# One graph-network layer with per-edge-type mean aggregation and typed linear maps

A Trainium2 kernel in raw Bass, and a series of changes to it. Each change is traced through the code, then its result is given.

The kernel normalises the node features, splits them into two float16 halves, stores them in `h_table`, and then works through edge tiles in pairs. For each pair the Pool queue gathers source rows into slots of `G`, the vector engine builds one-hot windows in `oh`, and `sums` multiplies the two into one of four PSUM banks, which `add` folds into the ring buffer `S`. In every eighth pair one tile is fetched by matmul instead and copied into `G` by `act_fetch` on the scalar engine. Finished 128-node blocks are scaled by reciprocal counts, multiplied by the weights, passed through the maximum with zero and added to `x`. Counting semaphores order the engines: `landed` for gathers, `oh_ready` for one-hots, `pair_mm` for matmuls, `s_add` for ring updates and `fetched` for the copied tile.

## The inputs

The reference program's inputs, by name, type and shape:

~~~text
x: float32 [3125, 128]
src: int32 [50000]
dst: int32 [50000]
edge_type_16: int32 [50000]
node_type_8: int32 [3125]
L0_gnn_W_edge: float32 [16, 128, 128]
L0_gnn_b_edge: float32 [16, 128]
L0_gnn_W_node: float32 [8, 128, 128]
L0_gnn_b_node: float32 [8, 128]
~~~

## The kernel

This version passes the check below. Parts that the changes do not touch are left out, as marked.

~~~python
import concourse.bass as bass
from concourse import mybir
from contextlib import ExitStack
F32, F16, I32 = mybir.dt.float32, mybir.dt.float16, mybir.dt.int32
ALU = mybir.AluOpType
ACT = mybir.ActivationFunctionType
AX = mybir.AxisListType
def gnn_layer(nc, x, src, dst, etype, ntype, w_edge, b_edge, w_node, b_node, out):
    N, D = x.shape
    E = src.shape[0]
    R = w_edge.shape[0]
    K = w_node.shape[0]
    P = 128
    NB = (N + P - 1) // P
    SEG = 8
    NLAST = N - (NB - 1) * P
    NT = (E + P - 1) // P
    NTF = E // P
    ELAST = E - NTF * P
    CH = (NT + P - 1) // P
    TC = CH * P
    PAIRS = (NT + 1) // 2
    W = 24
    W0 = 14
    RING = 4 * P
    PPB = 8
    LATE = 3
    NEAR = 2
    BODY = 4 * PPB
    ITERS = (PAIRS - LATE) // BODY
    assert PAIRS - LATE - ITERS * BODY == 1 and NB == 4 * ITERS + 1 and R * W <= 512
    AHEAD = 128
    TURN = 8
    H_SCALE = 4096.0
    MID = NB * P // 2
    assert MID <= 2048
    FETCH_PARTS = ((0, 9), (9, 17), (17, NB))
    assert 2 * (LATE + ITERS * BODY) <= NTF
    PADTYPE = 64
    PER = BODY + 2
    QUADS = (NT + 3) // 4
    WQ = 44
    CB = 7
    CA = 5
    CITERS = QUADS // (2 * CB)
    assert CITERS * 2 * CB == QUADS and 2 * QUADS == PAIRS and CB * WQ <= 512
    CN = NB * P + WQ
    RCW = NB * R * P // P
    h_table = nc.dram_tensor("h_table", (NB * P, 2 * D), F16, kind="Internal").ap()
    cnt_table = nc.dram_tensor("cnt_table", (NB, R, P), F32, kind="Internal").ap()
    rc_table = nc.dram_tensor("rc_table", (NB, R, P), F32, kind="Internal").ap()
    ctx = ExitStack()
    with ctx:
        def sb(name, shape, dt):
            return ctx.enter_context(nc.sbuf_tensor(name, shape, dt))
        def ps(name, shape, dt=F32):
            return ctx.enter_context(nc.psum_tensor(name, shape, dt))
        def sem(name):
            return ctx.enter_context(nc.semaphore(name))
# ... lines 60 to 65 left out
        MROWS = 3 * CH + 1
        meta_i = union_b[:, 0:MROWS * P].bitcast(I32).rearrange("p (c e) -> p c e", e=P)
        meta_f = union_b[:, MROWS * P:2 * MROWS * P].rearrange("p (c e) -> p c e", e=P)
        cnt_q = [union_b[0:R, 0:CN], union_a[0:R, 0:CN]]
# ... lines 70 to 76 left out
        vv = sb("vv", [P, 3, NB], F32)
        src_t = sb("src_t", [P, TC], I32)
        union_d = sb("union_d", [P, 3 * TC + QUADS], F32)
        dst_t = union_d[:, 0:TC]
# ... lines 81 to 83 left out
        rel = union_d[:, 2 * TC:3 * TC]
        seg = sb("seg", [P, TC], F32)
        relq = sb("relq", [P, 4 * QUADS], F16)
        et16 = sb("et16", [P, 4 * QUADS], F16)
        nviol = sb("nviol", [P, 2], F32)
        base_i = sb("base_i", [1, TC // 2], I32)
        ring_i = sb("ring_i", [1, TC // 2], I32)
        quad_i = sb("quad_i", [1, QUADS], I32)
        flag = sb("flag", [1, 1], I32)
        pair16 = sb("pair16", [P, PAIRS], F32)
        iota = sb("iota", [P, R * P + 1], F16)
        iota_w = iota[:, 0:R * W]
        iota1 = iota[:, 1:R * P + 1]
        id32 = sb("id32", [P, P], F32)
        id16 = sb("id16", [P, P], F16)
        ones = sb("ones", [P, P], F32)
        kcol = sb("kcol", [P, 1], F32)
        wmask = sb("wmask", [P, NB, K], F32)
        w_all = sb("w_all", [P, R + K, D], F32)
        bias = sb("bias", [P, D], F32)
        bsel = sb("bsel", [P, NB * P], F32)
        S = sb("S", [P, R, RING + W], F32)
        G = sb("G", [P, 2 * (BODY + LATE), 2 * D], F16)
        src_s = sb("src_s", [P, 1], I32)
        oh = sb("oh", [P, 4, 2, R * W], F16)
        union_c = sb("union_c", [P, 8 * CB * (R + WQ)], F16)
        tcnt = union_c[:, 0:8 * CB * R].rearrange("p (q t c) -> p q t c", q=2, t=R)
        ncnt = union_c[:, 8 * CB * R:].rearrange("p (q n c) -> p q n c", q=2, n=WQ)
        count_of = oh[:, :, :, :].rearrange("p o a c -> p (o a c)")[:, 0:WQ * 4 * CB].rearrange(
            "p (n c) -> p n c", n=WQ)
        assert NB * P <= 8 * CB * (R + WQ)
        fetch = union_c[:, 0:NB * P].rearrange("p (b e) -> p b e", e=P)
        src_row = sb("src_row", [P, 2, P], I32)
        src_r16 = sb("src_r16", [P, 2, P], F16)
        node_col = sb("node_col", [P, NB], F32)
        node_of = union_d.bitcast(F16)[:, 0:NB * P].rearrange("p (b e) -> p b e", e=P)
        dg = sb("dg", [P, 2, K, P], F16)
        hN = sb("hN", [P, 2, K, P], F32)
        viol = hN[:, :, :, :].rearrange("p q k n -> p (q k n)")
        bs = sb("bs", [64, 2, P], F32)
        os_ = sb("os", [P, 2, D], F32)
        nt_row = G[:, :, :].rearrange("p s d -> p (s d)").bitcast(I32)[:, 0:NB * P]
        goh = G[:, 8:8 + R * P // (2 * D), :].rearrange("p s d -> p (s d)")
        grc = sb("grc", [R, P], F32)
# ... lines 128 to 133 left out
        acc = [ps(f"acc{q}", [P, 512]) for q in range(4)]
        misc = ps("misc", [P, 512])
        node_ps = ps("node_ps", [P, K, P])
        out_ps = ps("out_ps", [P, P])
# ... lines 138 to 161 left out
        seg_ready = sem("seg_ready")
        viol_ready = sem("viol_ready")
        viol_sum = sem("viol_sum")
        flag_ready = sem("flag_ready")
        zeroed_s = sem("zeroed_s")
        mask_ready = sem("mask_ready")
        cvec = sem("cvec")
        c_oh = sem("c_oh")
        c_mm = sem("c_mm")
        c_out = sem("c_out")
        c_out_v = sem("c_out_v")
        rc_ready = sem("rc_ready")
        rc_stored = sem("rc_stored")
        issuing = sem("issuing")
        landed = [sem(f"landed{m}") for m in range(TURN)]
        oh_ready = sem("oh_ready")
        pair_mm = sem("pair_mm")
        s_add = sem("s_add")
        rc_in = [sem("rc_in0"), sem("rc_in1")]
        scaled = sem("scaled")
        zeroed = sem("zeroed")
        dg_ready = sem("dg_ready")
        node_mm = sem("node_mm")
        hn_ready = sem("hn_ready")
        out_mm = sem("out_mm")
        fin = sem("fin")
        os_free = sem("os_free")
        row_in = [sem("row_in0"), sem("row_in1")]
        row_used = sem("row_used")
        count_set = sem("count_set")
        fetch_oh = sem("fetch_oh")
# ... lines 193 to 203 left out
        FLAG_MAX = 1 << 20
        def sp_load_rc(sp, b, p):
            sp.wait_ge(scaled, b + 1)
            sp.dma_start(rcb[:, p, :, :].rearrange("p t n -> p (t n)"),
                         rc_table[bass.ds(b, 1)].rearrange("o t n -> o (t n)").to_broadcast([P, R * P])
                         ).then_inc(rc_in[p], 16)
        def sp_load_row(sp, b, p):
            sp.wait_ge(row_used, b + 1)
            tile = 2 * (LATE + PPB * b + PPB - 1) + 1
            sp.dma_start(src_row[:, p, :],
                         src[bass.ds(tile * P, P)].rearrange("(o e) -> o e", o=1).to_broadcast([P, P])
                         ).then_inc(row_in[p], 16)
        def dve_fetch(dve, b, p, use, part):
            if part == 0:
                dve.wait_ge(row_in[p], (use + 1) * 16)
                nc.vector.tensor_scalar(src_r16[:, p, :], src_row[:, p, :], float(-MID), None,
                                        ALU.add).then_inc(row_used, 1)
                dve.wait_ge(fetch_mm, b + 1)
                dve.wait_ge(row_used, b + 3)
            first, end = FETCH_PARTS[part]
            nc.vector.tensor_tensor(fetch[:, first:end, :],
                                    src_r16[:, p:p + 1, :].to_broadcast([P, end - first, P]),
                                    node_of[:, first:end, :], ALU.is_equal).then_inc(fetch_oh, 1)
        def pe_fetch(pe, b, part):
            pe.wait_ge(fetch_oh, 3 * b + part + 1)
            if part == 0:
                pe.wait_ge(fetched, b + 1)
            for k in range(*FETCH_PARTS[part]):
                last = nc.tensor.matmul(misc[:, 0:2 * D], fetch[:, k, :], hh[:, k, :],
                                        start=(k == 0), stop=(k == NB - 1))
            if part == 2:
                last.then_inc(fetch_mm, 1)
        def act_fetch(act, b):
            act.wait_ge(fetch_mm, b + 2)
            nc.scalar.activation(G[:, 2 * slot_of(LATE + PPB * b + PPB - 1) + 1, :], misc[:, 0:2 * D],
                                 ACT.Copy).then_inc(fetched, 1)
        def sp_store(sp, b, p, use, rows=P):
            sp.wait_ge(fin, b + 3)
            sp.dma_start(out[bass.ds(b * P, rows), :], os_[0:rows, p, :]).then_inc(stored[p], 16)
            sp.wait_ge(stored[p], (use + 1) * 16)
            sp.sem_inc(os_free, 1)
        def act_node(act, b, p):
            act.wait_ge(node_mm, b + 1)
            for k in range(K):
                last = nc.scalar.activation(dg[:, p, k, :], id16[:, :], ACT.Copy,
                                            scale=wmask[:, bass.ds(b, 1), k])
            last.then_inc(dg_ready, 1)
        def act_node_out(act, b, p):
            act.wait_ge(node_mm, b + 3)
            act.wait_ge(out_mm, b + 1)
            nc.scalar.activation(bs[0:40, p, :], bsel[0:40, bass.ds(b * P, P)], ACT.Copy)
            nc.scalar.activation(hN[:, p, :, :], node_ps[:, :, :], ACT.Copy,
                                 scale=1.0 / H_SCALE).then_inc(hn_ready, 1)
        def act_zero(act, b, r):
            act.wait_ge(scaled, b + 3)
            nc.scalar.activation(S[:, :, r * P:(r + 1) * P], zeros3, ACT.Copy).then_inc(zeroed, 1)
        def pe_node(pe, b, p):
            pe.wait_ge(dg_ready, b + 1)
            pe.wait_ge(hn_ready, b + 1)
            for half in range(2):
                kk = slice(half * K // 2, (half + 1) * K // 2)
                for part in range(2):
                    last = nc.tensor.matmul(node_ps[:, kk, :],
                                            hh[:, bass.ds(b, 1), part * D:(part + 1) * D].rearrange("p o d -> p (o d)"),
                                            dg[:, p, kk, :], start=(part == 0), stop=(part == 1))
            last.then_inc(node_mm, 1)
        def pe_out_node(pe, b, p, into=None, rows=P):
            into = out_ps if into is None else into
            pe.wait_ge(hn_ready, b + 2)
            if into is out_ps:
                pe.wait_ge(fin, b + 2)
            for k in range(K):
                nc.tensor.matmul(into[0:rows, 0:D], hN[:, p, k, 0:rows], w_all[:, R + k, :],
                                 start=(k == 0), stop=False)
            nc.tensor.matmul(into[0:rows, 0:D], bs[0:40, p, 0:rows], bias[0:40, :], start=False, stop=False)
        def pe_out_edge(pe, b, p, half, into=None, rows=P):
            into = out_ps if into is None else into
            if half == 0:
                pe.wait_ge(scaled, b + 3)
            for t in range(half * R // 2, (half + 1) * R // 2):
                last = nc.tensor.matmul(into[0:rows, 0:D], Sn[:, p, t, 0:rows], w_all[:, t, :],
                                        start=False, stop=(t == R - 1))
            if half == 1:
                last.then_inc(out_mm, 1)
        def pe_out(pe, b, p):
            pe_out_node(pe, b, p)
            pe_out_edge(pe, b, p, 0)
            pe_out_edge(pe, b, p, 1)
        def dve_scale(dve, b, p, r, use, rows=P):
            dve.wait_ge(rc_in[p], (use + 1) * 16)
            dve.wait_ge(out_mm, b + 1)
            if rows == P:
                dve.wait_ge(zeroed, b + 1)
            nc.vector.tensor_tensor(Sn[:, p, :, 0:rows], S[:, :, r * P:r * P + rows], rcb[:, p, :, 0:rows],
                                    ALU.mult).then_inc(scaled, 1)
        def dve_finish(dve, b, p, result=None, rows=P):
            result = out_ps if result is None else result
            dve.wait_ge(out_mm, b + 3)
            dve.wait_ge(os_free, b + 1)
            nc.vector.scalar_tensor_tensor(os_[0:rows, p, :], result[0:rows, 0:D], 0.0,
                                           xs[0:rows, bass.ds(b, 1), :].rearrange("p o d -> p (o d)"),
                                           ALU.max, ALU.add).then_inc(fin, 1)
        def windows(row, c0, n, engine):
            got = []
            for v in range(0, n, 4):
                m = min(4, n - v)
                got += nc.values_load_multi_w_load_instructions(
                    row[0:1, bass.ds(c0 + v, m)], engines=[engine], min_val=0,
                    max_val=(RING - 1 if row is ring_i else N - 1),
                    skip_runtime_bounds_check_because="dst is a node; the path's test bounds it")[1]
            return got
        def slot_of(pair):
            return (pair + BODY) % (BODY + LATE)
        def is_fetched(pair, a):
            return a == 1 and pair != PAIRS - 1 and pair >= LATE and (pair - LATE) % PPB == PPB - 1
        def gathers_upto(pair, a):
            return 2 * pair + a - sum(is_fetched(p, 1) for p in range(pair))
        def wait_landed(engine, n):
            engine.wait_ge(landed[n % TURN], 16 * (n // TURN + 1))
        def gather(pool, slot, index, done):
            nc.gpsimd.indirect_dma_start(
                out=G[:, slot, :], out_offset=None, in_=h_table[:, :],
                in_offset=bass.IndirectOffsetOnAxis(ap=index, axis=0)).then_inc(done, 16)
        block = ctx.enter_context(nc.Block())
        @block.sync
        def _(sp):
            sp.wait_ge(xpad_set, 1)
            for c in range(5):
                full = min(5, NB - 1 - 5 * c)
                sp.dma_start(xs[:, 5 * c:5 * c + full, :],
                             x[5 * c * P:(5 * c + full) * P, :].rearrange("(b p) d -> p b d", p=P)
# ... lines 335 to 359 left out
                def body(i, first):
                    for g in range(4):
                        if not (first and g < 2):
                            sp_load_row(sp, 4 * i + g, g % 2)
                        sp_load_rc(sp, 4 * i + g, g % 2)
                        if not (first and g < 2):
                            sp_store(sp, 4 * i + g - 2, g % 2, 2 * i + g // 2 - 1)
# ... lines 367 to 373 left out
                def one(b, p, use, rows=P):
                    sp.wait_ge(g_rc, b + 1)
                    sp.dma_start(rc_table[bass.ds(b, 1)].rearrange("o t n -> (o t) n"),
                                 grc[:, :]).then_inc(g_rcst, 16)
                    sp.wait_ge(g_rcst, (b + 1) * 16)
                    sp_load_rc(sp, b, p)
                    sp_store(sp, b, p, use, rows)
# ... lines 381 to 387 left out
        def _(pool):
# ... lines 389 to 391 left out
            nc.gpsimd.memset(bias[:, :], 0.0).then_inc(consts, 1)
            pool.wait_ge(consts, 1)
            nc.gpsimd.affine_select(out=id32[:, :], in_=id32[:, :], compare_op=ALU.not_equal, fill=1.0,
                                    base=0, pattern=[[-1, P]], channel_multiplier=1).then_inc(consts, 1)
            pool.wait_ge(consts, 3)
            nc.gpsimd.tensor_copy(id16[:, :], id32[:, :]).then_inc(consts, 1)
            with nc.allow_low_precision(reason="integers up to 2048 are exact in float16"):
                nc.gpsimd.iota(iota[:, :], pattern=[[1, R * P + 1]], base=0, channel_multiplier=0,
                               allow_small_or_imprecise_dtypes=True)
            nc.gpsimd.iota(pair16[:, :], pattern=[[16, PAIRS]], base=0, channel_multiplier=0,
                           allow_small_or_imprecise_dtypes=True).then_inc(consts, 1)
            pool.wait_ge(consts, 5)
            nc.gpsimd.iota(kcol[32:64, :], pattern=[[0, 1]], base=0, channel_multiplier=1,
                           allow_small_or_imprecise_dtypes=True).then_inc(consts, 1)
            pool.wait_ge(consts, 6)
            nc.gpsimd.iota(node_col[:, :], pattern=[[P, NB]], base=-MID, channel_multiplier=1,
                           allow_small_or_imprecise_dtypes=True)
            nc.gpsimd.memset(S[:, :, :], 0.0).then_inc(zeroed_s, 1)
            nc.gpsimd.memset(bsel[0:64, :], 0.0).then_inc(zeroed_s, 1)
            pool.wait_ge(src_ready, 1)
            pool.wait_ge(h_stored, 16 * 5)
            for j in range(LATE):
                for a in range(2):
                    gather(pool, 2 * (BODY + j) + a, src_t[:, 2 * j + a:2 * j + a + 1],
                           landed[2 * j + a])
            pool.wait_ge(flag_ready, 1)
            bad = pool.value_load(flag[0:1, 0:1], min_val=0, max_val=FLAG_MAX)
            pool.wait_ge(mask_ready, 1)
            with pool.If(bad < 1):
                for n in range(2 * LATE - NEAR):
                    wait_landed(pool, n)
                for pair in range(LATE, PAIRS):
                    if pair >= LATE + BODY:
                        pool.wait_ge(pair_mm, pair - LATE + 1)
                    for a in range(2):
                        if not is_fetched(pair, a):
                            n = gathers_upto(pair, a)
                            wait_landed(pool, n - NEAR)
                            pool.sem_inc(issuing, 1)
                            gather(pool, 2 * slot_of(pair) + a, src_t[:, 2 * pair + a:2 * pair + a + 1], landed[n % TURN])
            with pool.Else():
                for s in range(0, NB, SEG):
                    with pool.Fori(0, min(SEG, NB - s) * NT) as n:
                        pool.wait_ge(g_src, s * NT + n + 1)
                        pool.sem_inc(issuing, 1)
                        gather(pool, 0, src_s[:, 0:1], g_rows[s // SEG])
                        pool.wait_ge(g_rows[s // SEG], (n + 1) * 16)
        PARTS = [slice(0, 15), slice(15, NB)]
        @block.scalar
        def _(act):
            act.wait_ge(xpad_set, 1)
            nc.scalar.activation(vv[:, 1, :], vv[:, 1, :], ACT.Sqrt)
            row = 0
            for arr in (src, dst, etype):
                act.dma_start(meta_i[:, row:row + CH - 1, :],
# ... lines 447 to 461 left out
            def relu(c):
                act.wait_ge(rstd_ready, 1 if c < 3 else 2)
                for b in range(5 * c, 5 * c + 5):
                    last = nc.scalar.activation(hf[:, b, :], xs[:, b, :], ACT.Relu, scale=rstd[:, b:b + 1],
                                                bias=nmr[:, b:b + 1])
                last.then_inc(relu_done, 1)
            def high(c):
                act.wait_ge(relu_done, c + 1)
                nc.scalar.activation(hh[:, 5 * c:5 * c + 5, 0:D], hf[:, 5 * c:5 * c + 5, :],
                                     ACT.Copy).then_inc(hi_done, 1)
            def std(part):
                act.wait_ge(var_ready, part + 1)
                nc.scalar.activation(vv[:, 2, PARTS[part]], vv[:, 0, PARTS[part]], ACT.Sqrt).then_inc(std_ready, 1)
# ... lines 475 to 479 left out
            act.wait_ge(meta_tr, 2)
            nc.scalar.activation(dst_t[:, :], acc[1][:, :], ACT.Copy).then_inc(dst_out, 1)
            relu(3)
            high(2)
            high(3)
            nc.scalar.activation(src_t[:, :], acc[0][:, 0:TC], ACT.Copy).then_inc(src_ready, 1)
            act.wait_ge(meta_tr, 4)
            nc.scalar.activation(et_t[:, :], acc[2][:, :], ACT.Copy).then_inc(et_out, 1)
            nc.scalar.activation(et16[:, :], acc[2][:, 0:4 * QUADS], ACT.Copy).then_inc(et_out, 1)
            nc.scalar.activation(nt_t[:, :], misc[:, 0:NB], ACT.Copy).then_inc(et_out, 1)
            for s in (zeroed, hn_ready, fetched):
                act.sem_inc(s, 1)
            act.wait_ge(consts, 6)
            act.wait_ge(meta_tr, 4)
            act.wait_ge(h_ready, 5)
            nc.scalar.activation(count_of, iota_w[:, 0:WQ].unsqueeze(2).to_broadcast([P, WQ, 4 * CB]),
                                 ACT.Copy).then_inc(count_set, 1)
            for buf in cnt_q:
                nc.scalar.activation(buf, zcol[0:R, :].to_broadcast([R, CN]), ACT.Copy).then_inc(cnt_zeroed, 1)
            act.wait_ge(src_ready, 1)
            act.wait_ge(flag_ready, 1)
            bad = act.value_load(flag[0:1, 0:1], min_val=0, max_val=FLAG_MAX)
            with act.If(bad < 1):
                act.wait_ge(seg_ready, 1)
                act.wait_ge(cnt_zeroed, 2)
                for i in range(CITERS):
                    for q in range(2):
                        batch = 2 * i + q
                        at = windows(quad_i, batch * CB, CA, mybir.EngineType.Activation)
                        act.wait_ge(c_mm, batch + 2)
                        for v in range(CA):
                            last = nc.scalar.activation(cnt_q[(q + v) % 2][:, bass.ds(at[v], WQ)],
                                                        acc[2 + q][0:R, v * WQ:(v + 1) * WQ], ACT.Copy)
                        last.then_inc(c_out, 1)
                act.wait_ge(mask_ready, 1)
                act_node(act, 0, 0)
                nc.scalar.activation(node_of, node_col[:, :].unsqueeze(2).to_broadcast([P, NB, P]),
                                     ACT.Copy).then_inc(count_set, 1)
                act.wait_ge(ind_ready, 1)
                def body(i, first):
                    for g in range(4):
                        b = 4 * i + g
                        act_node_out(act, b, g % 2)
                        if not (first and g == 0):
                            act_zero(act, b - 1, (g - 1) % 4)
                        act_node(act, b + 1, (g + 1) % 2)
                        act_fetch(act, b)
                body(0, True)
                for i in range(1, ITERS):
                    body(i, False)
                act_node_out(act, NB - 1, 0)
            with act.Else():
                act.wait_ge(mask_ready, 1)
                def sweep(b):
                    with act.Fori(0, NT) as t:
                        n = b * NT + t
                        act.wait_ge(g_mm, n + 1)
                        nc.scalar.activation(src_s[:, 0:1], src_t[:, bass.ds(t, 1)],
                                             ACT.Copy).then_inc(g_src, 1)
                def one(b, p):
                    sweep(b)
                    act_node(act, b, p)
                    act.wait_ge(g_rc, b + 1)
                    act_node_out(act, b, p)
                    act_zero(act, b, p)
# ... lines 545 to 549 left out
        def _(pe):
            pe.wait_ge(consts, 3)
            pe.wait_ge(meta_cast, 1)
            for a in range(3):
                for c in range(CH):
                    last = nc.tensor.transpose(acc[a][:, c * P:(c + 1) * P], meta_f[:, a * CH + c, :], id32[:, :])
                last.then_inc(meta_tr, 1)
            nc.tensor.transpose(misc[:, 0:P], meta_f[:, 3 * CH, :], id32[:, :]).then_inc(meta_tr, 1)
            pe.wait_ge(dst_out, 1)
            nc.tensor.matmul(acc[3][:, 0:TC // 2], ones[0:1, :], dst_t[0:1, 0:TC:2],
                             start=True, stop=True).then_inc(base_bc, 1)
            pe.wait_ge(viol_ready, 1)
            pe.wait_ge(et_out, 3)
            nc.tensor.matmul(misc[0:1, 256:257], ones[:, 0:1], nviol[:, 1:2],
                             start=True, stop=True).then_inc(viol_sum, 1)
            pe.wait_ge(h_ready, 5)
# ... lines 566 to 574 left out
            with pe.If(bad < 1):
# ... lines 576 to 591 left out
                pe.wait_ge(w_in, 64)
                def sums(pair, bank, g_slot, o, added):
                    for a in range(2):
                        if not is_fetched(pair, a):
                            wait_landed(pe, gathers_upto(pair, a))
                    pe.wait_ge(oh_ready, pair + 1)
                    if not (isinstance(added, int) and added == 0):
                        pe.wait_ge(s_add, added)
                    window = acc[bank][:, 0:R * W].rearrange("p (t n) -> p t n", n=W)
                    for a, w in ((1, W), (0, W0)):
                        for part in range(2):
                            last = nc.tensor.matmul(window[:, :, 0:w],
                                                    G[:, 2 * g_slot + a, part * D:(part + 1) * D],
                                                    oh[:, o, a, 0:R * w].rearrange("p (t n) -> p t n", n=w),
                                                    start=(a == 1 and part == 0), stop=(a == 0 and part == 1))
                    last.then_inc(pair_mm, 1)
                pe.wait_ge(c_out_v, 2 * CITERS + 1)
                for j in range(LATE):
# ... lines 610 to 613 left out
                def body(i, first):
                    for u in range(BODY):
                        if u % PPB == PPB - 1:
                            pe.wait_ge(fetched, 4 * i + u // PPB + 2)
                        added = u if first else LATE + i * PER + (u - 3 if u >= 4 else u - 5)
                        pair = i * BODY + LATE + u
                        sums(pair, (u + LATE) % 4, slot_of(pair), u % 4, added)
                        g, v = u // PPB, u % PPB
                        before = not (first and g == 0)
                        if v == 0 and before:
                            pe_out_node(pe, 4 * i + g - 1, (g - 1) % 2)
                        if v == 2 and before:
                            pe_out_edge(pe, 4 * i + g - 1, (g - 1) % 2, 0)
                        if v == 3 and before:
                            pe_out_edge(pe, 4 * i + g - 1, (g - 1) % 2, 1)
                        if v in (4, 5, 6):
                            pe_fetch(pe, 4 * i + g, v - 4)
                        if v == 6:
                            pe_node(pe, 4 * i + g + 1, (g + 1) % 2)
# ... lines 633 to 644 left out
                def tile(s, n, first, last_tile):
                    pe.wait_ge(g_rows[s // SEG], (n - s * NT + 1) * 16)
                    pe.wait_ge(g_oh, n + 1)
                    for q in range(4):
                        for part in range(2):
                            nc.tensor.matmul(acc[q][:, :], G[:, 0, part * D:(part + 1) * D],
                                             goh[:, q * 512:(q + 1) * 512],
                                             start=first and part == 0, stop=last_tile and part == 1)
                    nc.tensor.matmul(misc[0:R, 0:P], gt[:, :], gn[:, :],
                                     start=first, stop=last_tile).then_inc(g_mm, 1)
                def one(s, b, p):
                    pe.wait_ge(g_blk, b + 1)
                    tile(s, b * NT, True, False)
                    with pe.Fori(1, NT - 1) as t:
                        tile(s, b * NT + t, False, False)
                    tile(s, b * NT + NT - 1, False, True)
                    pe_node(pe, b, p)
                    pe_out(pe, b, p)
# ... lines 663 to 668 left out
        def _(dve):
            steps = [0]
            def own(ins):
                ins.then_inc(vstep, 1)
                steps[0] += 1
            def settle():
                dve.wait_ge(vstep, steps[0])
# ... lines 676 to 681 left out
            def chunk(c):
                dve.wait_ge(x_in[c], 32 if c == 4 else 16)
                for b in range(5 * c, 5 * c + 5):
                    own(nc.vector.bn_stats(stats[:, b, :], xs[:, b, :]))
                settle()
                for b in range(5 * c, 5 * c + 5):
                    own(nc.vector.bn_aggr(mv[:, b, :], stats[:, b, :]))
            def variance(part):
                settle()
                nc.vector.tensor_scalar(vv[:, 0, PARTS[part]], mv[:, PARTS[part], 1], 1e-5, None,
                                        ALU.add).then_inc(var_ready, 1)
# ... lines 693 to 707 left out
            def split(c):
                bb = slice(5 * c, 5 * c + 5)
                dve.wait_ge(relu_done, c + 1)
                if c < 2:
                    own(nc.vector.tensor_copy(hh[:, bb, 0:D], hf[:, bb, :]))
                    settle()
                else:
                    dve.wait_ge(hi_done, c - 1)
                nc.vector.tensor_tensor(hh[:, bb, D:2 * D], hf[:, bb, :], hh[:, bb, 0:D],
                                        ALU.subtract).then_inc(h_ready, 1)
# ... lines 718 to 759 left out
            def in_range(cols, values, low, high):
                own(nc.vector.tensor_scalar(viol[:, cols], values, -0.5 * (low + high), 2.0 / (high - low + 1),
                                            ALU.add, ALU.mult))
# ... lines 763 to 771 left out
            dve.wait_ge(viol_sum, 1)
            nc.vector.tensor_copy(flag[:, :], misc[0:1, 256:257]).then_inc(flag_ready, 1)
            own(nc.vector.tensor_copy(base_i[:, :], dst_t[0:1, 0:TC:2]))
            own(nc.vector.tensor_copy(quad_i[:, :], dst_t[0:1, 0:4 * QUADS:4]))
# ... lines 776 to 797 left out
            def rc_of(rc, ind, count, steps_before, done):
                nc.vector.tensor_scalar(ind, count, 1.0, None, ALU.min).then_inc(cvec, 1)
                nc.vector.tensor_scalar(rc, count, 1.0, H_SCALE, ALU.max, ALU.mult).then_inc(cvec, 1)
                dve.wait_ge(cvec, steps_before + 2)
                nc.vector.reciprocal(rc, rc).then_inc(done, 1)
            with dve.If(bad < 1):
                DVE = mybir.EngineType.DVE
                def count_oh(batch, q):
                    c0 = batch * 4 * CB
                    for one_hots, column, n in ((tcnt, et16, R), (ncnt, relq, WQ)):
                        last = nc.vector.tensor_tensor(
                            one_hots[:, q, :, :],
                            column[:, bass.ds(c0, 4 * CB)].unsqueeze(1).to_broadcast([P, n, 4 * CB]),
                            count_of[:, 0:n, :], ALU.is_equal)
                    last.then_inc(c_oh, 1)
                def count_out(q, at):
                    for v in range(CA, CB):
                        last = nc.vector.tensor_copy(cnt_q[(q + v) % 2][:, bass.ds(at[v - CA], WQ)],
                                                     acc[q][0:R, v * WQ:(v + 1) * WQ])
                    last.then_inc(c_out_v, 1)
# ... lines 818 to 827 left out
                for q in range(2):
# ... lines 829 to 831 left out
                    count_out(q, at)
                def onehot(o, cols):
                    for a, width in ((0, R * W0), (1, R * W)):
                        last = nc.vector.tensor_scalar(oh[:, o, a, 0:width], iota_w[:, 0:width], cols[:, a:a + 1],
                                                       None, ALU.is_equal)
                    last.then_inc(oh_ready, 1)
                def add(pair, bank, at, adds):
                    dve.wait_ge(pair_mm, BODY + pair + 1)
                    dve.wait_ge(s_add, adds)
                    span = S[:, :, bass.ds(at, W)]
                    nc.vector.tensor_tensor(span, span,
                                            acc[bank][:, 0:R * W].rearrange("p (t n) -> p t n", n=W),
                                            ALU.add).then_inc(s_add, 1)
                dve.wait_ge(seg_ready, 1)
                dve.wait_ge(c_mm, 2 * CITERS + 1)
                onehot(1, seg[:, 0:2])
                onehot(2, seg[:, 2:4])
                onehot(3, seg[:, 4:6])
                at = windows(ring_i, 0, LATE, DVE)
                for j in range(LATE):
                    ahead = j + LATE
                    onehot(j, seg[:, 2 * ahead:2 * ahead + 2])
                    add(j, j, at[j], j)
                dve.wait_ge(c_out, 2 * CITERS + 1)
                dve.wait_ge(c_out_v, 2 * CITERS + 1)
                dve.wait_ge(cnt_zeroed, 2)
                nc.vector.tensor_tensor(cnt[:, 0:NB * P], cnt[:, 0:NB * P], cnt_q[1][:, 0:NB * P],
                                        ALU.add).then_inc(cnt_ready, 1)
                dve.wait_ge(cnt_ready, 1)
                nc.vector.tensor_scalar(bsel[0:R, :], cnt[:, 0:NB * P], 1.0, None, ALU.min).then_inc(ind_ready, 1)
                dve.wait_ge(count_set, 2)
                dve.wait_ge(cnt_moved, 32)
                nc.vector.tensor_scalar(rc_w, rc_w, 1.0, H_SCALE, ALU.max, ALU.mult).then_inc(cvec, 1)
                dve.wait_ge(cvec, 1)
                nc.vector.reciprocal(rc_w, rc_w).then_inc(rc_ready, 1)
                def body(i, first):
                    n0 = LATE + i * PER
                    done = 0
                    for u in range(BODY):
                        pair = LATE + i * BODY + u
                        g, v = u // PPB, u % PPB
                        if u % 4 == 0:
                            at = windows(ring_i, LATE + i * BODY + u, 4, DVE)
                        ahead = pair + 3
                        onehot((u + 3) % 4, seg[:, 2 * ahead:2 * ahead + 2])
                        if v in (1, 2, 3):
                            dve_fetch(dve, 4 * i + g, g % 2, 2 * i + g // 2, v - 1)
                        add(pair, (u + LATE) % 4, at[u % 4], n0 + done)
                        done += 1
                        if u == BODY - 1:
                            dve.wait_ge(zeroed, 4 * i + g + 1)
                            dve.wait_ge(s_add, n0 + done)
                            nc.vector.tensor_tensor(S[:, :, 0:W], S[:, :, 0:W], S[:, :, RING:RING + W],
                                                    ALU.add).then_inc(s_add, 1)
                            done += 1
                            dve.wait_ge(s_add, n0 + done)
                            nc.vector.memset(S[:, :, RING:RING + W], 0.0).then_inc(s_add, 1)
                            done += 1
                        if v == PPB - 1:
                            dve.wait_ge(s_add, n0 + done)
                            dve_scale(dve, 4 * i + g, g % 2, g, 2 * i + g // 2)
                        if v == 5 and not (first and g == 0):
                            dve_finish(dve, 4 * i + g - 1, (g - 1) % 2)
                    assert done == PER
                body(0, True)
                for i in range(1, ITERS):
                    body(i, False)
                at = windows(ring_i, PAIRS - 1, 1, DVE)
                add(PAIRS - 1, (PAIRS - 1) % 4, at[0], LATE + ITERS * PER)
                dve.wait_ge(s_add, LATE + ITERS * PER + 1)
                dve_scale(dve, NB - 1, 0, 0, (NB - 1) // 2, NLAST)
                dve_finish(dve, NB - 2, 1)
                dve_finish(dve, NB - 1, 0, misc, NLAST)
            with dve.Else():
                nc.vector.memset(bbase[:, 0:1], 0.0).then_inc(g_vec, 1)
                GV = 6
                def tile(b, t):
                    n = b * NT + t
                    v0 = 1 + b + n * GV
                    def done(k):
                        dve.wait_ge(g_vec, v0 + k)
                    dve.wait_ge(g_mm, n + 1)
                    done(0)
                    d, v, lo, hi, col = (gcol[:, k:k + 1] for k in range(5))
                    nc.vector.tensor_tensor(v, dst_t[:, bass.ds(t, 1)], bbase[:, 0:1],
                                            ALU.subtract).then_inc(g_vec, 1)
                    done(1)
# ... lines 919 to 951 left out
_INS = ['x', 'src', 'dst', 'edge_type_16', 'node_type_8', 'L0_gnn_W_edge', 'L0_gnn_b_edge', 'L0_gnn_W_node',
        'L0_gnn_b_node']
def kernel(**inputs):
# ... lines 955 to 960 left out
    for name in _INS:
        a = _np.ascontiguousarray(inputs[name])
        arrays[f"in_{name}_dram"] = a
        args.append(nc.dram_tensor(f"in_{name}_dram", a.shape, _mybir.dt.from_np(a.dtype), kind="ExternalInput").ap())
    n, d = inputs['x'].shape
    args.append(nc.dram_tensor("out_0_dram", (n, d), _mybir.dt.float32, kind="ExternalOutput").ap())
# ... lines 967 to 970 left out
~~~

## The check

Each version is built for the chip and then run in the instruction-level simulator with its race detector on. The run must end, and the outputs must be finite and agree with the reference within bounds. A version can fail by a data race (a PSUM bank conflict among them), a semaphore race, a deadlock, NaN or inf, wrong values, a read of memory that it has not written, or a refusal by the build. The simulator fills memory that was never written with NaN and refuses most reads of bytes that still belong to an earlier tile.

## Change 1, to the kernel above

~~~diff
--- before.py
+++ after.py
@@ -104,7 +104,8 @@
         bsel = sb("bsel", [P, NB * P], F32)
         S = sb("S", [P, R, RING + W], F32)
         G = sb("G", [P, 2 * (BODY + LATE), 2 * D], F16)
-        src_s = sb("src_s", [P, 1], I32)
+        src_s = sb("src_s", [P, 2 * BODY], I32)
+        seg_s = sb("seg_s", [P, 2 * BODY], F32)
         oh = sb("oh", [P, 4, 2, R * W], F16)
         union_c = sb("union_c", [P, 8 * CB * (R + WQ)], F16)
         tcnt = union_c[:, 0:8 * CB * R].rearrange("p (q t c) -> p q t c", q=2, t=R)
@@ -174,6 +175,7 @@
         rc_stored = sem("rc_stored")
         issuing = sem("issuing")
         landed = [sem(f"landed{m}") for m in range(TURN)]
+        staged = sem("staged")
         oh_ready = sem("oh_ready")
         pair_mm = sem("pair_mm")
         s_add = sem("s_add")
@@ -233,9 +235,9 @@
                                         start=(k == 0), stop=(k == NB - 1))
             if part == 2:
                 last.then_inc(fetch_mm, 1)
-        def act_fetch(act, b):
+        def act_fetch(act, b, g):
             act.wait_ge(fetch_mm, b + 2)
-            nc.scalar.activation(G[:, 2 * slot_of(LATE + PPB * b + PPB - 1) + 1, :], misc[:, 0:2 * D],
+            nc.scalar.activation(G[:, 2 * (PPB * g + PPB - 1) + 1, :], misc[:, 0:2 * D],
                                  ACT.Copy).then_inc(fetched, 1)
         def sp_store(sp, b, p, use, rows=P):
             sp.wait_ge(fin, b + 3)
@@ -313,7 +315,7 @@
                     skip_runtime_bounds_check_because="dst is a node; the path's test bounds it")[1]
             return got
         def slot_of(pair):
-            return (pair + BODY) % (BODY + LATE)
+            return BODY + pair if pair < LATE else (pair - LATE) % BODY
         def is_fetched(pair, a):
             return a == 1 and pair != PAIRS - 1 and pair >= LATE and (pair - LATE) % PPB == PPB - 1
         def gathers_upto(pair, a):
@@ -421,14 +423,18 @@
                 for n in range(2 * LATE - NEAR):
                     wait_landed(pool, n)
                 for pair in range(LATE, PAIRS):
-                    if pair >= LATE + BODY:
-                        pool.wait_ge(pair_mm, pair - LATE + 1)
+                    u = (pair - LATE) % BODY
+                    if u % PPB == 0:
+                        pool.wait_ge(pair_mm, pair + min(PPB, PAIRS - pair + PPB - 1))
+                    if u % (BODY // 2) == 0 and pair < PAIRS - 1:
+                        pool.wait_ge(staged, (pair - LATE) // (BODY // 2) + 1)
                     for a in range(2):
                         if not is_fetched(pair, a):
                             n = gathers_upto(pair, a)
                             wait_landed(pool, n - NEAR)
                             pool.sem_inc(issuing, 1)
-                            gather(pool, 2 * slot_of(pair) + a, src_t[:, 2 * pair + a:2 * pair + a + 1], landed[n % TURN])
+                            gather(pool, 2 * slot_of(pair) + a, src_s[:, 2 * u + a:2 * u + a + 1] if pair < PAIRS - 1 else
+                                   src_t[:, 2 * pair + a:2 * pair + a + 1], landed[n % TURN])
             with pool.Else():
                 for s in range(0, NB, SEG):
                     with pool.Fori(0, min(SEG, NB - s) * NT) as n:
@@ -500,7 +506,16 @@
             act.wait_ge(flag_ready, 1)
             bad = act.value_load(flag[0:1, 0:1], min_val=0, max_val=FLAG_MAX)
             with act.If(bad < 1):
+                H = BODY // 2
+                def stage(i, half):
+                    c0 = 2 * LATE + 2 * BODY * i + 2 * H * half
+                    nc.scalar.activation(src_s[:, 2 * H * half:2 * H * (half + 1)],
+                                         src_t[:, bass.ds(c0, 2 * H)], ACT.Copy)
+                    nc.scalar.activation(seg_s[:, 2 * H * half:2 * H * (half + 1)],
+                                         seg[:, bass.ds(c0, 2 * H)], ACT.Copy).then_inc(staged, 1)
                 act.wait_ge(seg_ready, 1)
+                stage(0, 0)
+                stage(0, 1)
                 act.wait_ge(cnt_zeroed, 2)
                 for i in range(CITERS):
                     for q in range(2):
@@ -523,7 +538,10 @@
                         if not (first and g == 0):
                             act_zero(act, b - 1, (g - 1) % 4)
                         act_node(act, b + 1, (g + 1) % 2)
-                        act_fetch(act, b)
+                        act_fetch(act, b, g)
+                        if g % 2 == 1:
+                            act.wait_ge(pair_mm, BODY + LATE + BODY * i + (g + 1) * PPB)
+                            stage(i + 1, g // 2)
                 body(0, True)
                 for i in range(1, ITERS):
                     body(i, False)
~~~

The change fixes `G` slots by position within a body, regroups the Pool waits on `pair_mm`, and has the scalar engine stage `src_t` and `seg` columns into `src_s` and `seg_s`, with gathers indexed from `src_s`. Two things are to be checked: whether each `stage` rewrites a half of `src_s` only after its gathers finish, and whether the `pair_mm` waits cover every reused `G` slot without deadlock.

In the ACT body `stage(i + 1, g // 2)` follows `act_fetch` at g = 1 and g = 3, behind a wait for `BODY + LATE + BODY * i + (g + 1) * PPB` on `pair_mm`. `add` waits for `BODY + pair + 1`, so the count starts at 32, and these waits mean u = 0..15, or 0..31, of body i is multiplied. `sums` waits for each pair's `landed` first, and the Trainium skill, "TensorE: Matmul & The Clock Gate", has matmuls complete in program order. The gathers that indexed the half have therefore landed. Pool waits for `staged` 2i + 1 at u = 0 and 2i + 2 at u = 16, matching the increments.

At each group of eight, Pool waits for `pair + 8`, which is pair − 25 complete. The group reuses the slots of pair − 32 to pair − 25, all read. `act_fetch` writes slot 8g + 7, equal to `slot_of`, and `is_fetched` keeps gathers off that half.

Every gather that pair − 25 needs is already issued. ACT's wait for u = 15 needs `fetched`, which ACT increments just before. No circle forms.

Verdict: it passes the check.

Result: the version passed the check.

## Change 2, on top of change 1

~~~diff
--- before.py
+++ after.py
@@ -866,9 +866,9 @@
                 onehot(2, seg[:, 2:4])
                 onehot(3, seg[:, 4:6])
                 at = windows(ring_i, 0, LATE, DVE)
+                dve.wait_ge(staged, 1)
                 for j in range(LATE):
-                    ahead = j + LATE
-                    onehot(j, seg[:, 2 * ahead:2 * ahead + 2])
+                    onehot(j, seg_s[:, 2 * j:2 * j + 2])
                     add(j, j, at[j], j)
                 dve.wait_ge(c_out, 2 * CITERS + 1)
                 dve.wait_ge(c_out_v, 2 * CITERS + 1)
@@ -890,8 +890,12 @@
                         g, v = u // PPB, u % PPB
                         if u % 4 == 0:
                             at = windows(ring_i, LATE + i * BODY + u, 4, DVE)
-                        ahead = pair + 3
-                        onehot((u + 3) % 4, seg[:, 2 * ahead:2 * ahead + 2])
+                        if u == BODY // 2 - 3:
+                            dve.wait_ge(staged, 2 * i + 2)
+                        if u == BODY - 3:
+                            dve.wait_ge(staged, 2 * i + 3)
+                        w = (u + 3) % BODY
+                        onehot(w % 4, seg_s[:, 2 * w:2 * w + 2])
                         if v in (1, 2, 3):
                             dve_fetch(dve, 4 * i + g, g % 2, 2 * i + g // 2, v - 1)
                         add(pair, (u + LATE) % 4, at[u % 4], n0 + done)
~~~

The change makes the vector engine's `onehot` calls read their columns from the staged `seg_s` instead of `seg`, with new waits on `staged`. Two things are to be checked: whether each `staged` count guarantees that column `2 * w` of `seg_s` holds the pair three ahead, and whether `stage` rewrites a half of `seg_s` only after every `onehot` reading its old columns has finished.

`stage(0, 0)` copies `seg` columns 6 to 37, pairs 3 to 18, and the wait for `staged` 1 precedes the reads of columns 2j for pairs 3 to 5. In a body the pair is 3 + 32i + u, so the pair three ahead sits at w = (u + 3) % 32. At u = 13, w is 16 and 2i + 2 counts `stage(i, 1)`. At u = 29, w is 0 and 2i + 3 counts `stage(i + 1, 0)`. In between, w stays inside the half already awaited, and w % 4 equals the former (u + 3) % 4.

`stage(i + 1, 0)` waits until u = 15 of body i is multiplied, and `stage(i + 1, 1)` until u = 31. `sums` waits for `oh_ready` at pair + 1, which that pair's `onehot` increments, so all sixteen readers of a half are finished.

The new waits close no circle. The `add` at u = 28 needed PE past `fetched` at u = 23, which ACT increments after `stage(i + 1, 0)`. The `add` at u = 12 needed `act_fetch` of block 4i, which follows `stage(i, 1)`.

Verdict: it passes the check.

Result: the version passed the check.

## Change 3, to the kernel above

~~~diff
--- before.py
+++ after.py
@@ -25,7 +25,7 @@
     RING = 4 * P
     PPB = 8
     LATE = 3
-    NEAR = 2
+    NEAR = 3
     BODY = 4 * PPB
     ITERS = (PAIRS - LATE) // BODY
     assert PAIRS - LATE - ITERS * BODY == 1 and NB == 4 * ITERS + 1 and R * W <= 512
~~~

The change raises `NEAR` from 2 to 3, so the Pool queue issues each gather after waiting for the one three places earlier. Two things are to be checked: whether every `landed` semaphore is still waited on at its previous count before a gather increments it again, and whether the gathers now outstanding together fit what the Pool DMA queue can hold.

Gather n adds 16 to `landed[n % TURN]`, with `TURN` 8. The Pool loop `range(2 * LATE - NEAR)` now waits for gathers 0, 1 and 2. The first gather of the main loop is `gathers_upto(3, 0)` = 6 and waits for 3, and each later n waits for n − 3. When n is issued, every gather through n − 3 has been awaited at its own count, including n − 8, the previous user of the semaphore. The gathers in flight, n − 2 to n, use three different semaphores. The Trainium skill, "DMA: Bandwidth & Descriptors", says only the full 16 means all data landed, and here no second DMA can fill a count early.

The prologue issues `2 * LATE` = 6 gathers with no `landed` wait between them, whatever `NEAR` is. The main loop now holds at most three of the same shape, so the peak of six stays.

Slot reuse rests on `pair_mm >= pair - LATE + 1`. With the count starting at 32 that is pair − 35 complete, the last user of the slot, and `NEAR` does not enter it.

Verdict: it passes the check.

Result: the version passed the check.

## Change 4, on top of change 2

~~~diff
--- before.py
+++ after.py
@@ -433,8 +433,7 @@
                             n = gathers_upto(pair, a)
                             wait_landed(pool, n - NEAR)
                             pool.sem_inc(issuing, 1)
-                            gather(pool, 2 * slot_of(pair) + a, src_s[:, 2 * u + a:2 * u + a + 1] if pair < PAIRS - 1 else
-                                   src_t[:, 2 * pair + a:2 * pair + a + 1], landed[n % TURN])
+                            gather(pool, 2 * slot_of(pair) + a, src_t[:, 2 * pair + a:2 * pair + a + 1], landed[n % TURN])
             with pool.Else():
                 for s in range(0, NB, SEG):
                     with pool.Fori(0, min(SEG, NB - s) * NT) as n:
~~~

The change makes every main-path gather take its index column from `src_t` directly, leaving the `src_s` staging and the `staged` waits in place. Two things are to be checked: whether the `src_t` column `2 * pair + a` is written and unchanged when each gather reads it, and whether the remaining `src_s` writes and `staged` waits stay ordered with all other users.

`src_t` is filled by an ACT `activation` from `acc[0]` that increments `src_ready`, and Pool waits for `src_ready` before its first gather. In the version it starts from, the first six gathers and those of the last pair already index `src_t` behind this wait. `stage` only reads `src_t`, and these two readers of `src_t`, which is in SBUF, need no order. Five chunks of five blocks give `NB` 25, `ITERS` 6 and `PAIRS` 196, so the last column is 391, inside `TC` = 512. `stage` starts at column 6 + 64i, so `src_s` column 2u + a held `src_t` column 2(3 + 32i + u) + a. The row indices are the same.

On this path `src_s` loses its reader, and its writes all come from ACT, in `stage`. The uses in the `Else` branch run only when the flag selects it. Each `stage` still increments `staged` once, so Pool's 2i + 1 and 2i + 2 and the vector engine's 2i + 2 and 2i + 3 meet the same counts.

The `pair_mm` wait before each rewrite also stays: `sums` waits for `oh_ready`, so the `onehot` reads of `seg_s` are finished by then.

Verdict: it passes the check.

Result: the version passed the check.

## Change 5, to the kernel above

~~~diff
--- before.py
+++ after.py
@@ -233,9 +233,9 @@
                                         start=(k == 0), stop=(k == NB - 1))
             if part == 2:
                 last.then_inc(fetch_mm, 1)
-        def act_fetch(act, b):
+        def act_fetch(act, b, g):
             act.wait_ge(fetch_mm, b + 2)
-            nc.scalar.activation(G[:, 2 * slot_of(LATE + PPB * b + PPB - 1) + 1, :], misc[:, 0:2 * D],
+            nc.scalar.activation(G[:, 2 * (PPB * g + PPB - 1) + 1, :], misc[:, 0:2 * D],
                                  ACT.Copy).then_inc(fetched, 1)
         def sp_store(sp, b, p, use, rows=P):
             sp.wait_ge(fin, b + 3)
@@ -523,7 +523,7 @@
                         if not (first and g == 0):
                             act_zero(act, b - 1, (g - 1) % 4)
                         act_node(act, b + 1, (g + 1) % 2)
-                        act_fetch(act, b)
+                        act_fetch(act, b, g)
                 body(0, True)
                 for i in range(1, ITERS):
                     body(i, False)
~~~

The change gives `act_fetch` the argument `g` and makes it write `G` at a slot computed from `g` alone, while `slot_of` keeps its form. Two things are to be checked: whether the slot `act_fetch` writes equals the one `sums` reads for that pair in every body, and whether no gather or pending matmul uses that slot when `act_fetch` writes it.

`sums` reads the slot `slot_of(pair)` = (pair + 32) % 35, and `act_fetch` for block b serves pair 10 + 8b. For b = 0 to 3 that gives 7, 15, 23 and 31, equal to 8g + 7. In body 1, b = 4 serves pair 42, whose slot is 74 % 35 = 4, while g = 0 gives slot 7. `sums` would read `G` row 2 · 4 + 1 = 9, which still holds pair 7's gathered row. That fault gives wrong values, which show only when outputs are compared.

`act_fetch` writes row 2 · 7 + 1 = 15. Under `slot_of`, row 15 then belongs to pair 45, a = 1: 77 % 35 = 7, and 42 % 8 = 2, so Pool gathers it. Pool's wait there is `pair_mm` 43; the count starts at 32, so only pairs 0 to 10 must be complete, and that implies only `act_fetch` for b = 0.

The b = 4 write waits for fetch matmuls issued at u = 4 to 6 of body 1. No wait orders it and the gather either way. Two unordered writes to one row of `G` are a data race, met during the run.

Verdict: it fails with a data race.

Result: the version failed with a data race.

~~~text
RaceCondition: Single-core race (core 0)
WRITE(G) without proper synchronization with prior op WRITE(G) which is Activation instruction #183, but this WRITE is only synchronized with Activation instructions through #135. The current op is SDMA packets on SWDGE queue 0 (qPoolDynamic) engines 0,1,2,3,4,5,6,7,8,9,10,11,12,13,14,15 (#86 on engine 0).
Prior Instruction I-3176 : ACT Activation wait:S[fetch_mm]>=6 out=[dt.float16@G_set+3840:[[17920, 128], [1, 256]]] in=[dt.float32@misc_set:[[512, 128], [1, 256]], 0, 1, 0] func=ActivationFunctionType.Copy  update:S[fetched]++1
[cut]
~~~

## Change 6, to the kernel above

~~~diff
--- before.py
+++ after.py
@@ -313,7 +313,7 @@
                     skip_runtime_bounds_check_because="dst is a node; the path's test bounds it")[1]
             return got
         def slot_of(pair):
-            return (pair + BODY) % (BODY + LATE)
+            return BODY + pair if pair < LATE else (pair - LATE) % BODY
         def is_fetched(pair, a):
             return a == 1 and pair != PAIRS - 1 and pair >= LATE and (pair - LATE) % PPB == PPB - 1
         def gathers_upto(pair, a):
~~~

The change redefines `slot_of` so that the first `LATE` pairs use the slots from `BODY` up and later pairs cycle through `BODY` slots. Two things are to be checked: whether the Pool wait `pair_mm >= pair - LATE + 1` covers the last reader of each `G` slot a gather overwrites, and whether the first gathers and `act_fetch` write the slots that `sums` reads.

From pair 3 on, slots now repeat every 32 pairs, so pair p overwrites the slot of p − 32. Pool's wait is still `pair_mm` at `pair - LATE + 1`. `add` waits for `BODY + pair + 1`, so the count starts at 32 and Pool's wait means that pair − 35 is complete. Pair 35 takes slot 0, last read by pair 3, yet its wait is 33, which needs only pair 0. `wait_landed(pool, n - NEAR)` follows earlier gathers, not matmuls.

The order that breaks is this: PE finishes pair 0, Pool passes 33, and the gather for pair 35, a = 0, writes `G` row 0 while PE still has pairs 1 and 2 ahead of it. `sums` for pair 3 then reads row 0 with no wait between. The wait falls `LATE` = 3 pairs short for each later pair too.

The other place agrees. The first gathers use `2 * (BODY + j) + a` and `slot_of(j)` is 32 + j; `act_fetch` and the PE body's call of `sums` both use `slot_of`. The short wait leaves a data race on `G`.

Verdict: it fails with a data race.

Result: the version failed with a data race.

~~~text
RaceCondition: Single-core race (core 0)
WRITE(G) without proper synchronization with prior op READ(G) which is PE instruction #426, but this WRITE is only synchronized with PE instructions through #411. The current op is SDMA packets on SWDGE queue 0 (qPoolDynamic) engines 0,1,2,3,4,5,6,7,8,9,10,11,12,13,14,15 (#66 on engine 0).
Prior Instruction I-4242 :  PE Matmult out=[dt.float32@acc3_set:[[512, 128], [24, 16], [1, 14]]] in=[dt.float16@oh_set:[[3072, 128], [1, 224]], dt.float16@G_set:[[17920, 128], [1, 128]]] start_tensor_calc=False stop_tensor_calc=False tile_size=(128, 128) tile_position=(0, 0) 
[cut]
~~~

## Change 7, on top of change 2

~~~diff
--- before.py
+++ after.py
@@ -315,7 +315,7 @@
                     skip_runtime_bounds_check_because="dst is a node; the path's test bounds it")[1]
             return got
         def slot_of(pair):
-            return BODY + pair if pair < LATE else (pair - LATE) % BODY
+            return (pair + BODY) % (BODY + LATE)
         def is_fetched(pair, a):
             return a == 1 and pair != PAIRS - 1 and pair >= LATE and (pair - LATE) % PPB == PPB - 1
         def gathers_upto(pair, a):
~~~

The change returns `slot_of` to a rotation over `BODY + LATE` slots, keeping `act_fetch`, the staging and the grouped Pool waits as they are. Two things are to be checked: whether the Pool's `pair_mm` waits cover the last reader of each `G` slot under this rotation, and whether `act_fetch` writes the slot that `sums` takes from `slot_of` in every body.

At each group of eight, Pool waits for `pair_mm` at pair + 8. The count starts at 32, so pair − 25 is complete. Under the rotation, pair p reuses the slot of p − 35, and the last of the group, pair + 7, needs pair − 28. The grouped wait covers every PE reader: at pair 43 it is 51, so pair 18 is done, while pairs 43 to 50 reuse the slots of 8 to 15.

`act_fetch` writes slot 8g + 7. That equals `slot_of` for b = 0 to 3, but b = 4 serves pair 42, and 74 % 35 = 4. `sums` would read the stale row 9 of `G`, a wrong value visible only in the outputs.

The write goes to row 15, which the rotation gives to pair 45, a = 1, a tile that Pool gathers. Pool's last waits on PE and ACT, pair 18 complete and `staged` 3, reach back only to `act_fetch` for b = 1. The b = 4 write follows fetch matmuls in body 1 at u = 4 to 6. Nothing orders it against the gather into the same row, so the two writes race during the run.

Verdict: it fails with a data race.

Result: the version failed with a data race.

~~~text
RaceCondition: Single-core race (core 0)
WRITE(G) without proper synchronization with prior op WRITE(G) which is Activation instruction #191, but this WRITE is only synchronized with Activation instructions through #153. The current op is SDMA packets on SWDGE queue 0 (qPoolDynamic) engines 0,1,2,3,4,5,6,7,8,9,10,11,12,13,14,15 (#86 on engine 0).
Prior Instruction I-3062 : ACT Activation wait:S[fetch_mm]>=6 out=[dt.float16@G_set+3840:[[17920, 128], [1, 256]]] in=[dt.float32@misc_set:[[512, 128], [1, 256]], 0, 1, 0] func=ActivationFunctionType.Copy  update:S[fetched]++1
[cut]
~~~
